# A change to a kernel

A Trainium2 kernel in raw Bass. Each change is traced through the code before it is run; then its result is given, and at the end why.

## The inputs

From the reference program:

~~~python
kernel_name = 'mk_gnn_preln_d4_gnn_r16_f1f02d'
~~~

The reference program's inputs, by name, type and shape:

~~~text
x: float32 [6250, 128]
src: int32 [100000]
dst: int32 [100000]
edge_attr_128: float32 [100000, 128]
edge_type_2: int32 [100000]
edge_type_200: int32 [100000]
L0_gnn_W1: float32 [128, 128]
L0_gnn_W2: float32 [128, 128]
L0_gnn_W3: float32 [128, 128]
L0_gnn_re_attention_weight: float32 [200]
L0_gnn_u: float32 [384]
L0_gnn_en_weight: float32 [128, 128]
L0_gnn_re_weight: float32 [128, 128]
L0_gnn_re_specific_attention: float32 [128]
L1_gnn_W: float32 [128, 128]
L1_gnn_att_src: float32 [8, 16]
L1_gnn_att_dst: float32 [8, 16]
L1_gnn_bias: float32 [128]
L2_gnn_w_self_W: float32 [128, 128]
L2_gnn_w_self_b: float32 [128]
L2_gnn_w_nei_W: float32 [128, 128]
L2_gnn_w_edge_W: float32 [128, 128]
L3_gnn_W_data: float32 [128, 128]
L3_gnn_b_data: float32 [128]
L3_gnn_W_control: float32 [128, 128]
L3_gnn_b_control: float32 [128]
L3_gnn_W_self: float32 [128, 128]
L3_gnn_b_self: float32 [128]
~~~

## The kernel

This version passes the check below. Parts that the changes do not touch are left out, as marked.

~~~python
from contextlib import ExitStack
import concourse.bass as bass
from concourse import mybir
ALU = mybir.AluOpType
ACT = mybir.ActivationFunctionType
F32 = mybir.dt.float32
BF16 = mybir.dt.bfloat16
I32 = mybir.dt.int32
I16 = mybir.dt.int16
AX_X = mybir.AxisListType.X
RMAX = bass.bass_isa.ReduceOp.max
RADD = bass.bass_isa.ReduceOp.add
N = 6250
D = 128
# ... lines 15 to 20 stand in the diff
WN = 256
NT0 = E // 128 + NW
NTL = (E + NW * 142) // 128
NTB = 7
# ... lines 25 to 31 stand in the diff
NC1 = NL1 // 16
LAG0 = GS + 10
LAG1 = 33
class Count:
    def __init__(self, sem):
        self.sem, self.n, self.at = sem, 0, {}
    def one(self, name=None):
        self.n += 1
        if name is not None:
            self.at[name] = self.n
        return 1
def program(nc, x, src, dst, edge_attr_128, edge_type_2, edge_type_200,
# ... lines 44 to 48 left out
    with ctx:
        def sb(name, shape, dt=F32):
            return ctx.enter_context(nc.sbuf_tensor(name, shape, dt))
        def sem(name):
            return ctx.enter_context(nc.semaphore(name))
        def dram(name, shape, dt=F32):
            return nc.dram_tensor(name, shape, dt).ap()
        XS = sb("XS", [128, NT, D])
        HN = sb("HN", [128, NT, 144])
        RA = sb("RA", [128, 6528])
        RB = sb("RB", [128, NW * 292])
        RC = sb("RC", [128, 6528])
# ... lines 61 to 79 left out
        TRI = sb("TRI", [128, 128])
        ONES = sb("ONES", [128, 128])
# ... lines 82 to 90 left out
        ST = sb("ST", [128, 640])
        SI = sb("SI", [128, 64], I32)
        RDEG = sb("RDEG", [128, NT])
        CUM0 = sb("CUM0", [128, NW])
        I16A = sb("I16A", [128, 16], I16)
        PS = [ctx.enter_context(nc.psum_tensor(f"PS{i}", [128, 512], F32)) for i in range(8)]
# ... lines 97 to 101 left out
        REC0 = dram("REC0", (NTB * 128 * 128, 1), I32)
        REC1 = dram("REC1", (E + 128, 1), I32)
        RECX = dram("RECX", (E // 16 + 1, 128), I32)
        RECA = dram("RECA", (E, 2), I32)
        RECB = dram("RECB", (E, 2), I32)
        EA = dram("EA", (E, D))
        TW0 = dram("TW0", (NTB, 128), I16)
        TW1 = dram("TW1", (NTB, 128), I16)
        TBT = dram("TBT", (NTB, 128), I32)
        KFD = dram("KFD", (128, NTB * 128))
        I3D = dram("I3D", (128, NTB * 128), I32)
        ATTD = dram("ATTD", (128, NW * WN))
        (iW1, iW2, iW3, iEN, iRE, iGW, iSS, iNE, iED, iDA, iCO, iSE) = range(12)
        s_const = sem("constants")
# ... lines 116 to 122 stand in the diff
        s_gen_get = [sem(f"gen_get{i}") for i in range(2)]
        s_gen_rows = [sem(f"gen_rows{i}") for i in range(2)]
        s_gen_rec = sem("gen_rec")
        s_v1, s_recx = sem("rec1_stored"), sem("recx_stored")
        s_tput, s_wtab = sem("tables_put"), sem("windows_load")
        s_rr, s_rl = sem("rec_rows"), sem("rec_end")
        s_put = [sem(f"scatter{i}") for i in range(8)]
# ... lines 130 to 160 left out
        s_wtr_t = sem("wtr_t")
        s_attl, s_own_t, own = sem("att_load"), sem("own_t"), Count(sem("own_v"))
# ... lines 163 to 186 stand in the diff
        RR = RC[:, 0:NTB * 128].rearrange("p (b l) -> p b l", l=128)
        RRI = RR.bitcast(I32)
        RL = RC[:, NTB * 128:NTB * 128 + 128].bitcast(I32)
        RLF = RC[:, NTB * 128 + 128:NTB * 128 + 256]
        HNF = HN[:, :, :].rearrange("p a b -> p (a b)")
        KR = [HNF[:, k * 896:(k + 1) * 896].rearrange("p (b l) -> p b l", l=128) for k in range(5)]
        DI1 = HNF[:, 5 * 896:6 * 896].bitcast(I32).rearrange("p (b l) -> p b l", l=128)
        GD = GR[:, 0:32 * 128].rearrange("p (a d) -> p a d", d=128)
        ATT = RB[:, 0:NW * WN]
        ACC = RA[:, 0:NW * WN]
        HF = HN[:, :, 0:128]
        R0 = RC[:, 0:NTB * 128].rearrange("p (b l) -> p b l", l=128)
        K0 = [RC[:, (k + 1) * 896:(k + 2) * 896].rearrange("p (b l) -> p b l", l=128) for k in range(3)]
        DI0 = RC[:, 4 * 896:5 * 896].bitcast(I32).rearrange("p (b l) -> p b l", l=128)
        TYP, KEYA = SC1, SC1
        wsel_s = RC[:, 5 * 896:5 * 896 + 2 * NREL]
        V3R, U3B = RC[:, 5376 + 512:5376 + 640], RC[:, 5376 + 640:5376 + 768]
        RET, V1B = ST[:, 500:628], RC[:, 512:640]
        PB = RB[:, 0:NW * WN]
        S0, QE = SC1, SC2
        MG, FG, ZG = ST[:, 0:80], ST[:, 80:160], ST[:, 160:240]
        GM, SW = ST[:, 240:320], ST[:, 320:352]
        MR = ST[0:1, 352:356]
        junk = RC[:, 0:2 * WN].rearrange("p (a b) -> p a b", b=WN)
# ... lines 211 to 263 left out
        ROW_PASSES = (NTL, NT0, NT0, NT0, NT0, NL1, NTL, NTL)
# ... lines 265 to 267 left out
        before = {}
        for k_ in (ATTR, SUM0, SUM0 + 1, SUM0 + 2, MEAN, TYPED):
            before[k_] = sum(ROW_PASSES[i] for i in before)
        def window(e, regs, tab, t):
            if t % 16 == 0:
                e.load(regs, tab[0:1, t:t + 16])
            return e.snap(regs[t % 16], min_val=0, max_val=NW - 1)
        block = ctx.enter_context(nc.Block())
        @block.vector
        def _(v):
# ... lines 278 to 291 stand in the diff
                v.wait_ge(c.sem, c.n)
                v.tensor_copy(tmp, tot).then_inc(c.sem, c.one())
                if padded:
                    ti = SI[:, 8:8 + nb]
                    v.wait_ge(c.sem, c.n)
                    v.tensor_scalar(ti, tot, 127.0, None, ALU.add).then_inc(c.sem, c.one())
                    v.wait_ge(c.sem, c.n)
                    v.tensor_scalar(ti, ti, 7, None, ALU.arith_shift_right).then_inc(c.sem, c.one())
                    v.wait_ge(c.sem, c.n)
                    v.tensor_copy(tmp, ti).then_inc(c.sem, c.one())
                v.wait_ge(c.sem, c.n)
                v.tensor_tensor_scan(cum, ONES[:, 0:nb], tmp, 0.0, ALU.mult, ALU.add).then_inc(c.sem, c.one())
                v.wait_ge(c.sem, c.n)
                v.tensor_tensor(tmp, cum, tmp, ALU.subtract).then_inc(c.sem, c.one())
                v.wait_ge(c.sem, c.n)
# ... lines 307 to 344 stand in the diff
            own_done(prep)
            v.tensor_tensor(v1, v1, wi, ALU.bitwise_or).then_inc(prep.sem, prep.one())
            own_done(prep)
# ... lines 348 to 389 stand in the diff
                for b in range(1, NW):
                    v.wait_ge(prep.sem, prep.n)
# ... lines 392 to 394 left out
            v.tensor_copy(tf, SI[:, 0:NTB]).then_inc(prep.sem, prep.one())
            windows(cum0, W0F)
            v.tensor_copy(CUM0[:, :], cum0).then_inc(prep.sem, prep.one())
            v.tensor_copy(I16A[:, 0:NTB], W0F).then_inc(prep.sem, prep.one("tw0"))
            tot1, nt1, cum1, st1, sh1 = (ST[:, 384 + 32 * k:384 + 32 * k + NW] for k in range(5))
            v.tensor_scalar(wi, slot(1), 8, None, ALU.arith_shift_right).then_inc(prep.sem, prep.one())
            own_done(prep)
            v.tensor_copy(wk, wi).then_inc(prep.sem, prep.one())
            v.memset(cnt1, 0.0).then_inc(prep.sem, prep.one())
# ... lines 404 to 412 stand in the diff
            v.tensor_tensor_scan(st1, ONES[:, 0:NW], tot1, 0.0, ALU.mult, ALU.add).then_inc(prep.sem, prep.one())
            own_done(prep)
            v.tensor_copy(ti, st1).then_inc(prep.sem, prep.one())
            own_done(prep)
            v.tensor_scalar(ti, ti, 4, 4, ALU.arith_shift_right, ALU.logical_shift_left).then_inc(prep.sem, prep.one())
# ... lines 418 to 421 left out
            v.tensor_tensor(nt1[:, 1:NW], st1[:, 1:NW], al1[:, 0:NW - 1], ALU.subtract).then_inc(prep.sem, prep.one())
# ... lines 423 to 425 left out
            v.tensor_scalar(ti, ti, 7, None, ALU.arith_shift_right).then_inc(prep.sem, prep.one())
# ... lines 427 to 429 left out
            v.tensor_tensor_scan(cum1, ONES[:, 0:NW], nt1, 0.0, ALU.mult, ALU.add).then_inc(prep.sem, prep.one())
# ... lines 431 to 437 left out
            v.tensor_tensor(nt1[:, 1:NW], sh1[:, 1:NW], sh1[:, 0:NW - 1], ALU.subtract).then_inc(prep.sem, prep.one())
# ... lines 439 to 448 left out
            v.tensor_scalar(BTF, BTF, float(E), None, ALU.min).then_inc(prep.sem, prep.one())
            own_done(prep)
            v.tensor_scalar(BTA, BTF, float(LAST), None, ALU.min).then_inc(prep.sem, prep.one())
# ... lines 452 to 456 left out
            v.tensor_copy(I16A[:, 8:8 + NTB], W1F).then_inc(prep.sem, prep.one())
            v.tensor_scalar(BTF, BTF, 0.0625, None, ALU.mult).then_inc(prep.sem, prep.one())
            own_done(prep)
            v.tensor_copy(SI[:, 44:44 + NTB], BTF).then_inc(prep.sem, prep.one())
            v.tensor_copy(SI[:, 52:52 + NTB], BTA).then_inc(prep.sem, prep.one("tb"))
            own_done(prep)
            def decode(di, dst_f, srci, sh, mask):
                if mask is None:
                    v.tensor_scalar(di, srci, sh, None, ALU.arith_shift_right).then_inc(prep.sem, prep.one())
                else:
                    v.tensor_scalar(di, srci, sh, mask, ALU.arith_shift_right, ALU.bitwise_and).then_inc(prep.sem, prep.one())
# ... lines 468 to 470 left out
            v.wait_ge(s_rr, 16 * NTB)
# ... lines 472 to 481 left out
            v.tensor_scalar(RL, RL, 14, None, ALU.arith_shift_right).then_inc(prep.sem, prep.one())
# ... lines 483 to 509 left out
            def wsel(t):
                if t >= 2:
                    v.wait_ge(s_wsel, t - 1)
                v.scalar_tensor_tensor(out=wsel_s[:, (t % 2) * NREL:(t % 2 + 1) * NREL], in0=IOTA[:, 0:NREL],
                                       scalar=TYP[:, t:t + 1], in1=RELB[:, :], op0=ALU.is_equal, op1=ALU.mult,
                                       accum_out=WE0[:, t:t + 1]).then_inc(s_wsel, 1)
# ... lines 516 to 523 left out
            def sum_pass(i, acc, tab, key, weighted=False, choose=False, own_terms=False):
                n, base = ROW_PASSES[i], before[i]
                for t in range(n + 2):
                    if t < n:
# ... lines 528 to 535 left out
                        if t >= 4:
                            v.wait_ge(s_mm, base + t - 3)
# ... lines 538 to 540 left out
                        else:
                            v.tensor_scalar(OH[:, t % 4, :], IOTA[:, :], key[:, t:t + 1], None,
                                            ALU.is_equal).then_inc(s_oh, 1)
                    if t >= 2:
                        k = t - 2
                        w = window(v, regs, tab, k)
                        v.wait_ge(s_mm, base + k + 1)
                        if k:
                            v.wait_ge(s_ad, base + k)
                        sl = acc[:, bass.ds(w * WN, WN)]
                        v.tensor_tensor(sl, sl, PS[k % 4][:, 0:WN], ALU.add).then_inc(s_ad, 1)
                v.wait_ge(s_ad, base + n)
# ... lines 553 to 576 left out
            v.memset(RA[:, NP:NW * WN], 0.0).then_inc(misc.sem, misc.one())
# ... lines 578 to 604 left out
            for g in range(13):
                k0, k1 = 4 * g, min(4 * g + 4, NT)
                v.wait_ge(s_hn, 26 + g + 1)
                for k in range(k0, k1):
                    if k >= 2 and k % 2 == 0:
                        v.wait_ge(s_tq, k)
                    v.scalar_tensor_tensor(out=OH[:, k % 2, 0:128], in0=HN[:, k, 0:128], scalar=1.0, in1=V3R,
                                           op0=ALU.mult, op1=ALU.mult, accum_out=HN[:, k, 128:129]).then_inc(s_tq, 1)
# ... lines 613 to 630 left out
            def score(t):
# ... lines 632 to 634 left out
                v.scalar_tensor_tensor(out=junk[:, t % 2, :], in0=IOTA[:, :], scalar=KEY0[:, t:t + 1],
                                       in1=PB[:, bass.ds(w * WN, WN)], op0=ALU.is_equal, op1=ALU.mult,
                                       accum_out=S0[:, t:t + 1]).then_inc(s_score, 1)
            def group_step(g, k):
# ... lines 639 to 655 left out
                elif k == 5:
                    v.wait_ge(soft.sem, soft.n)
                    v.tensor_reduce(GM[:, g:g + 1], QE[:, sl], AX_X, ALU.max).then_inc(s_gmax, 1)
                elif k == 6:
                    v.wait_ge(s_gmax_t, g + 1)
                    v.tensor_reduce(MR[:, g % 4:g % 4 + 1], PS[4 + g % 2][0:1, 0:128], AX_X, ALU.max).then_inc(s_gm2, 1)
# ... lines 662 to 671 left out
            for t in range(NT0 + GS + LAG0 + 4):
# ... lines 673 to 679 left out
                if 0 <= a < NT0:
                    if a >= 4:
                        v.wait_ge(s_oh0, a - 3)
                    v.tensor_scalar(OHB[:, a % 4, :], IOTAB[:, :], KEY0[:, a:a + 1], None, ALU.is_equal).then_inc(s_ohb, 1)
# ... lines 684 to 702 left out
            v.tensor_reduce(COLS[:, 12:13], ZG[:, 0:NG], AX_X, ALU.add).then_inc(fin0.sem, fin0.one("z"))
# ... lines 704 to 754 left out
            v.memset(RB[:, :], 0.0).then_inc(pre1.sem, pre1.one("sums"))
# ... lines 756 to 789 left out
            def chain_step(c, k):
                E_, G_ = ECH[c % 2], GRP[c % 3]
                fw, bw = F17[c % 2], F17[(c - 1) % 2]
                key = KEY1[0:1, 16 * c:16 * c + 1]
# ... lines 794 to 848 left out
                elif k == 18:
                    v.tensor_scalar(OHR, IOTA[0:1, :], key, None, ALU.is_equal).then_inc(chain.sem, chain.one())
                elif k == 19:
                    v.tensor_scalar(OHN, IOTA[0:1, :], key, None, ALU.not_equal).then_inc(chain.sem, chain.one(("ohr", c)))
# ... lines 853 to 868 left out
                else:
# ... lines 870 to 872 left out
                    v.tensor_copy(ST[:, 576:612], PS[7][:, 416:452]).then_inc(chain.sem, chain.one(("fac", c)))
# ... lines 874 to 892 left out
            for t in range(NL1 + LAG1 + 3):
                if t < NL1:
# ... lines 895 to 897 left out
                    v.tensor_scalar(OBR[:, t % 51, :], IOTAB[:, :], KEY1[:, t:t + 1], None, ALU.is_equal).then_inc(s_ob, 1)
# ... lines 899 to 961 left out
            v.tensor_copy(RC[:, 0:512], PS[4][:, :]).then_inc(post.sem, post.one())
            v.wait_ge(s_wtr_t, 2)
            v.tensor_copy(RC[:, 512:768], PS[5][:, 0:256]).then_inc(post.sem, post.one("wtr"))
# ... lines 965 to 1011 left out
            v.memset(RB[:, NP:NW * WN], 0.0).then_inc(post.sem, post.one())
# ... lines 1013 to 1021 left out
        def _(t_):
            def turn_four(bank, src_of, a, b, s):
                for k in range(a, b):
                    i = t_.transpose(bank[:, (k - a) * 128:(k - a + 1) * 128], src_of(k), IDENT[:, :])
# ... lines 1026 to 1036 stand in the diff
            with t_.If_ne(r_flag, 0):
                for r, nb in enumerate((16, 16, NW)):
# ... lines 1039 to 1048 stand in the diff
            t_.wait_ge(prep.sem, prep.at["rows"])
            columns(KR[3], (0, 1))
            columns(KR[4], (2, 3))
# ... lines 1052 to 1057 left out
            def sum_pass(i, own_terms=False):
                n, base = ROW_PASSES[i], before[i]
                for t in range(n):
                    if own_terms and t % 16 == 8 and t // 16 < NT:
# ... lines 1062 to 1066 left out
                        t_.matmul(PS[5][:, 0:128], RA[:, sl], WTR[0], start=True, stop=False)
                        t_.matmul(PS[5][:, 0:128], ONES[0:1, :], ROWS[0:1, 0:128], start=False, stop=True).then_inc(s_own_t, 1)
                    t_.wait_ge(s_oh, base + t + 1)
                    landed(t_, i, t)
                    if t >= 4:
                        t_.wait_ge(s_ad, base + t - 3)
# ... lines 1073 to 1119 left out
            t_.matmul(PS[5][:, 1:2], ONES[:, :], COLS[:, 8:9], start=True, stop=True).then_inc(s_misc_t, 1)
# ... lines 1121 to 1187 left out
            def chain_step(c, k):
# ... lines 1189 to 1198 left out
                elif k == 3:
                    t_.wait_ge(chain.sem, chain.at[("cf", c)])
                    t_.matmul(PS[7][:, 128:129], CFR, ONES[0:1, 0:1], start=True, stop=True).then_inc(s_ct, 1)
# ... lines 1202 to 1204 left out
                elif k == 5:
                    t_.wait_ge(chain.sem, chain.at[("cb", c)])
                    t_.matmul(PS[7][:, 384:385], CBR, ONES[0:1, 0:1], start=True, stop=True).then_inc(s_ct, 1)
# ... lines 1208 to 1273 left out
            for g in range(8):
                if g < 6:
                    neighbours(g + 1)
                if g:
                    turn_rows(3, g - 1)
                    k0, k1 = span8(g - 1)
                    for k in range(k0, k1):
# ... lines 1281 to 1283 left out
                        t_.matmul(PS[k % 4][:, 0:256], RA[:, k * 128:(k + 1) * 128], RC[:, 3 * 128:5 * 128], start=True, stop=False)
                        t_.matmul(PS[k % 4][:, 0:256], ONES[0:1, :], ROWS[0:1, 128:384], start=False, stop=True).then_inc(s_t3_t, 1)
            t_.wait_ge(s_te, 52)
            t_.wait_ge(s_t3, NT)
            for g in range(13):
# ... lines 1289 to 1291 left out
                t_.matmul(PS[4 + g % 4][:, 0:b - a], WTR[5], RA[:, a:b], start=True, stop=True).then_inc(s_self_t, 1)
            sum_pass(TYPED)
            all_added(TYPED)
            for t in range(NT):
                if t >= 4:
                    t_.wait_ge(s_out_v, t - 3)
# ... lines 1298 to 1306 stand in the diff
                a_.dma_start(COLS[:, k:k + 1], u[k * 128:(k + 1) * 128].rearrange("(p k) -> p k", k=1)).then_inc(s_par, 16)
            a_.dma_start(COLS[:, 3:4], re_att.rearrange("(p k) -> p k", k=1)).then_inc(s_par, 16)
# ... lines 1309 to 1312 left out
            for k, b in enumerate((w_self_b, b_data, b_control, b_self)):
# ... lines 1314 to 1318 left out
            def turned(i, g, to, free=None):
                k0, k1 = span8(g)
                for a, b in fours(k0, k1):
                    q = a // 4
                    a_.wait_ge(s_tr, 13 * i + q + 1)
                    a_.activation(to[:, a * 128:b * 128], PS[6 + q % 2][:, 0:(b - a) * 128], ACT.Relu).then_inc(s_te, 1)
            def relu_rows(i, g):
# ... lines 1326 to 1332 stand in the diff
                if g:
                    turned(0, g - 1, ACC)
                    relu_rows(0, g - 1)
            for layer in range(3):
# ... lines 1337 to 1342 left out
                for g in range(13):
                    a, b = 512 * g, min(512 * g + 512, NW * WN)
# ... lines 1345 to 1347 left out
            for g in range(13):
                a, b = 512 * g, min(512 * g + 512, NW * WN)
                a_.wait_ge(s_pb_t, g + 1)
                a_.activation(PB[:, a:b], PS[g % 4][:, 0:b - a], ACT.Copy).then_inc(s_pb, 1)
            for t in range(NT0 + GS + LAG0 + 4):
                g, r = divmod(t - GS - 8, GS)
                if r == 0 and 0 <= g < NG:
# ... lines 1355 to 1359 left out
                    a_.activation(S0[:, sl], QE[:, sl], ACT.Exp, accum_out=ZG[:, g:g + 1]).then_inc(s_exp, 1)
# ... lines 1361 to 1457 left out
        def _(p):
            def affine(t_, op, fill, pattern, cm, base):
                p.affine_select(out=t_, in_=t_, compare_op=op, fill=fill, base=base, pattern=pattern,
                                channel_multiplier=cm).then_inc(s_const, 1)
            p.memset(IDENT[:, :], 0.0).then_inc(s_const, 1)
            p.memset(TRI[:, :], 0.0).then_inc(s_const, 1)
            p.memset(ONES[:, :], 1.0).then_inc(s_const, 1)
            p.memset(BD[:, :], 1.0).then_inc(s_const, 1)
            p.wait_ge(s_const, 4)
            affine(IDENT[:, :], ALU.not_equal, 1.0, [[-1, 128]], 1, 0)
            affine(TRI[:, :], ALU.is_ge, 1.0, [[-1, 128]], 1, 0)
            affine(BD[:, :], ALU.is_ge, 0.0, [[-16, 8]], 1, 0)
            p.wait_ge(s_const, 7)
            affine(BD[:, :], ALU.is_ge, 0.0, [[16, 8]], -1, 15)
            p.iota(IOI[:, :], pattern=[[1, WN]], base=0, channel_multiplier=0).then_inc(s_const, 1)
            p.iota(SI[:, 0:NTB], pattern=[[128, NTB]], base=0, channel_multiplier=1).then_inc(s_const, 1)
            p.wait_ge(s_const, 9)
            p.tensor_copy(IOTA[:, :], IOI[:, :]).then_inc(s_const, 1)
            p.tensor_copy(IOTAB[:, :], IOI[:, :]).then_inc(s_const, 1)
            p.tensor_copy(IDENTB[:, :], IDENT[:, :]).then_inc(s_const, 1)
            p.memset(XS[:, NT - 1, :], 0.0).then_inc(s_const, 1)
# ... lines 1479 to 1486 stand in the diff
            with p.If_ne(r_flag, 0):
                p.iota(EID, pattern=[[1, EC]], base=0, channel_multiplier=EC).then_inc(s_gen_iota, 1)
                for r in range(3):
                    p.wait_ge(gen.sem, gen.at[f"pos{r}"])
                    for c in range(EC):
                        p.indirect_dma_start(BUFS[r % 2], bass.IndirectOffsetOnAxis(ap=GPI[:, c:c + 1], axis=0), VP[:, c, :],
                                             None).then_inc(s_gen_put, 16)
                p.wait_ge(gen.sem, gen.at["sorted"])
                for b in range(EC // 8):
# ... lines 1496 to 1498 left out
                    for k in range(8):
                        c = b * 8 + k
                        p.indirect_dma_start(GROWS[:, h * 8 + k, :], None, edge_attr_128,
# ... lines 1502 to 1524 stand in the diff
                for t in range(n):
                    if t >= 16:
                        p.wait_ge(s_mm, base + t - 15)
                    p.indirect_dma_start(GD[:, t % 16, :], None, table,
                                         bass.IndirectOffsetOnAxis(ap=idx[:, t:t + 1], axis=0)).then_inc(s_ring[t % 16], 16)
# ... lines 1530 to 1534 left out
            for t in range(NT0):
# ... lines 1536 to 1541 left out
                p.indirect_dma_start(RG0[:, s, :], None, TABQ,
                                     bass.IndirectOffsetOnAxis(ap=IDX0[:, t:t + 1], axis=0)).then_inc(s_ring[t % 16], 16)
            p.wait_ge(fin0.sem, fin0.at["z"])
            p.partition_all_reduce(COLS[:, 13:14], COLS[:, 12:13], 128, RADD).then_inc(s_fin_p, 1)
            p.wait_ge(s_tabg, 16 * 7)
            p.wait_ge(pre1.sem, pre1.at["sums"])
            for t in range(NL1):
# ... lines 1549 to 1552 left out
                p.indirect_dma_start(rows_of(t)[:, 0:136], None, TABG,
                                     bass.IndirectOffsetOnAxis(ap=IDX1[:, t:t + 1], axis=0)).then_inc(s_ring[t % 16], 16)
# ... lines 1555 to 1564 left out
            p.wait_ge(s_tabm[1], 16 * 3)
            p.wait_ge(s_i3l, 16)
# ... lines 1567 to 1576 stand in the diff
            s_.wait_ge(s_const, 16)
            for b in range(NTB):
                s_.dma_start(REC0[b * 16384:(b + 1) * 16384, :].rearrange("(p l) o -> p (l o)", l=128),
# ... lines 1580 to 1591 stand in the diff
                s_.wait_ge(gen.sem, gen.at["sorted"])
                s_.dma_start(REC1[0:E, :].rearrange("(p c) o -> p (c o)", c=EC), GKI).then_inc(s_gen_rec, 16)
                for b in range(EC // 8):
                    h = b % 2
                    s_.wait_ge(s_gen_get[h], 128 * (b // 2 + 1))
                    s_.dma_start(EA.rearrange("(p c) d -> p c d", c=EC)[:, b * 8:b * 8 + 8, :],
                                 GROWS[:, h * 8:h * 8 + 8, :]).then_inc(s_gen_rows[h], 16)
# ... lines 1599 to 1606 stand in the diff
            s_.dma_start(TW0.rearrange("b p -> p b"), I16A[:, 0:NTB], allow_slow_non_contiguous=True).then_inc(s_tput, 16)
            s_.wait_ge(s_tput, 16)
            s_.dma_start(WTAB0[0:1, :], TW0.rearrange("b p -> (b p)").rearrange("(a n) -> a n", a=1)).then_inc(s_wtab, 16)
            s_.wait_ge(prep.sem, prep.at["tb"])
            s_.dma_start(TW1.rearrange("b p -> p b"), I16A[:, 8:8 + NTB], allow_slow_non_contiguous=True).then_inc(s_tput, 16)
            s_.dma_start(TBT.rearrange("b p -> p b"), SI[:, 52:52 + NTB], allow_slow_non_contiguous=True).then_inc(s_tput, 16)
            s_.wait_ge(s_tput, 48)
            s_.dma_start(WTAB1[0:1, :], TW1.rearrange("b p -> (b p)").rearrange("(a n) -> a n", a=1)).then_inc(s_wtab, 16)
            s_.dma_start(RL, REC1[LAST:E, :].rearrange("(a l) o -> a (l o)", a=1).to_broadcast([128, 128])).then_inc(s_rl, 16)
# ... lines 1616 to 1620 left out
            with s_.If_eq(r_flag, 0):
                for t in range(NTL):
# ... lines 1623 to 1629 left out
                    s_.dma_start(GD[:, t % 16, :], edge_attr_128[bass.ds(b, 128), :]).then_inc(s_land[t % 8], 16)
            with s_.Else():
                for t in range(NTL):
# ... lines 1633 to 1639 left out
                    s_.dma_start(GD[:, t % 16, :], EA[bass.ds(b, 128), :]).then_inc(s_land[t % 8], 16)
            s_.wait_ge(s_ad, NTL)
            s_.dma_start(ATTD, ATT).then_inc(s_attd, 16)
            def put_rows(table, src_v, k0, k1, s):
                s_.dma_start(table.rearrange("(t p) d -> p t d", p=128)[:, k0:k1, :], src_v[:, k0:k1, :]).then_inc(s, 16)
# ... lines 1645 to 1652 stand in the diff
                    k0, k1 = span8(g)
                    s_.wait_ge(s_hn, 13 * layer + (k1 - 1) // 4 + 1)
# ... lines 1655 to 1701 left out
    for i, (shape, dtype) in enumerate(_OUTS):
# ... lines 1703 to 1707 left out
~~~

## The check

Each version is built for the chip and then run in the instruction-level simulator with its race detector on. The run must end, and the outputs must be finite and agree with the reference within bounds. A version can fail by a data race, a semaphore race, a deadlock, NaN or inf, wrong values, a read of memory that it has not written, or a refusal by the build. The simulator fills memory that was never written with NaN and refuses most reads of bytes that still belong to an earlier tile.

## Change 1, to the kernel above

~~~diff
--- before.py
+++ after.py
@@ -15,6 +15,11 @@
 E = 100000
 NREL = 200
 EP, EC = 125, 800
+SCOL = 782
+TAILC = E - 127 * SCOL
+CUT = 96
+DUMP = 7 * 16384 - 1
+FAR = 255 << 8
 NT = 49
 NP = NT * 128
 NW = 25
@@ -25,7 +30,7 @@
 BIG = 1.0e30
 PAD = 256 << 21
 LAST = E - 128
-SC_FIRST = 96
+SC_BRANCH, SC_FIRST = 88, 130
 GS = 11
 NG = -(-NT0 // GS)
 NL1 = 816
@@ -116,7 +121,7 @@
         s_src, s_dst, s_next, s_types = sem("src"), sem("dst"), sem("dst_next"), sem("types")
         s_x, s_par, s_pad = sem("x"), sem("params"), sem("pads")
         prep = Count(sem("prep_v"))
-        s_prep_t, s_flag = sem("prep_t"), sem("flag_max")
+        s_prep_t = sem("prep_t")
         s_join = sem("join")
         gen = Count(sem("gen_v"))
         s_gen_iota, s_gen_t, s_gen_load, s_gen_put = sem("gen_iota"), sem("gen_t"), sem("gen_load"), sem("gen_put")
@@ -163,24 +168,28 @@
         s_n3_t, s_n3, s_t3_t, s_t3 = sem("nei_t"), Count(sem("nei_v")), sem("tab3_t"), sem("tab3_a")
         s_bs, s_i3l, s_self_t, s_self = sem("b_self"), sem("i3_load"), sem("self_t"), sem("self_a")
         s_out_t, s_out_v, s_out = sem("out_t"), sem("out_v"), sem("out_put")
-        def edges(ap):
-            return ap.rearrange("(p c) -> p c", c=EC)
+        def load_edges(e, to, ap, s):
+            e.dma_start(to[0:127, :], ap[0:127 * SCOL].rearrange("(p c) -> p c", c=SCOL)).then_inc(s, 16)
+            e.dma_start(to[127:128, 0:TAILC], ap[127 * SCOL:E].rearrange("(p c) -> p c", p=1)).then_inc(s, 16)
         def slot(k, dt=I32):
-            v = RA[0:EP, k * EC:(k + 1) * EC]
+            v = RA[:, k * EC:k * EC + SCOL]
             return v if dt is F32 else v.bitcast(dt)
         def slotb(k, dt=I32):
-            v = RC[0:EP, k * EC:(k + 1) * EC]
+            v = RC[:, k * EC:k * EC + SCOL]
             return v if dt is F32 else v.bitcast(dt)
         work2 = RING[:, 0:6, :].rearrange("p a b -> p (a b)")[:, 0:EC]
         ringf = RING[:, 6:34, :].rearrange("p a b -> p (a b)")
         def rs(k):
+            return ringf[:, k * EC:k * EC + SCOL]
+        def rsg(k):
             return ringf[0:EP, k * EC:(k + 1) * EC]
         posi0, v0, v1 = slotb(4), slotb(5), slot(4)
         FLG = SI[:, 41:42]
+        FIRST = RB[:, 0:NW * CUT]
         BUFS = [RECA, RECB]
-        EID = rs(4).bitcast(I32)
+        EID = rsg(4).bitcast(I32)
         VP = RB[0:EP, 0:2 * EC].bitcast(I32).rearrange("p (c k) -> p c k", k=2)
-        GKI, GPI = rs(3).bitcast(I32), RB[0:EP, 4 * EC:5 * EC].bitcast(I32)
+        GKI, GPI = rsg(3).bitcast(I32), RB[0:EP, 4 * EC:5 * EC].bitcast(I32)
         GROWS = RB[0:EP, 5 * EC:5 * EC + 16 * 128].rearrange("p (a d) -> p a d", d=128)
         tf = ST[:, 320:327]
         cnt1 = ST[:, 352:352 + NW]
@@ -278,14 +287,15 @@
             def own_done(c):
                 if c.n:
                     v.wait_ge(c.sem, c.n)
-            def place(c, key, nb, padded, msk, scn, pos, posi, work, name, t_sem, t_val):
+            def place(c, key, nb, padded, msk, scn, pos, posi, work, name, t_sem, t_val, first=None):
+                ep, ec = key.shape
                 cnt, offs, tmp, tot = (work[:, 32 * k:32 * k + nb] for k in range(4))
                 cum = work[:, 128:128 + nb]
                 v.memset(work[:, :], 0.0).then_inc(c.sem, c.one())
                 for b in range(nb):
                     v.wait_ge(c.sem, c.n)
                     v.tensor_scalar(msk[b % 2], key, float(b), None, ALU.is_equal, ALU.add,
-                                    accum_out=cnt[0:EP, b:b + 1]).then_inc(c.sem, c.one())
+                                    accum_out=cnt[0:ep, b:b + 1]).then_inc(c.sem, c.one())
                 c.at[name + "_counted"] = c.n
                 v.wait_ge(t_sem, t_val + 2)
                 v.tensor_copy(tot, PS[1][:, 0:nb]).then_inc(c.sem, c.one())
@@ -307,38 +317,54 @@
                 v.tensor_scalar(tmp, tmp, 128.0 if padded else 1.0, -1.0, ALU.mult, ALU.add).then_inc(c.sem, c.one())
                 v.wait_ge(c.sem, c.n)
                 v.tensor_tensor(offs, tmp, PS[0][:, 0:nb], ALU.add).then_inc(c.sem, c.one())
+                cut = CUT if first else 0
+                if first:
+                    for b in range(nb):
+                        m, q = msk[b % 2].bitcast(I32)[:, 0:cut], FIRST[:, b * cut:(b + 1) * cut]
+                        v.wait_ge(c.sem, c.n)
+                        v.tensor_scalar(m, key[:, 0:cut], float(b), None, ALU.is_equal).then_inc(c.sem, c.one())
+                        v.wait_ge(c.sem, c.n)
+                        v.tensor_tensor_scan(q, work2[0:ep, 0:cut], m, offs[0:ep, b:b + 1], ALU.mult, ALU.add).then_inc(c.sem, c.one())
+                        v.wait_ge(c.sem, c.n)
+                        v.copy_predicated(pos[:, 0:cut], m, q).then_inc(c.sem, c.one())
+                    v.wait_ge(c.sem, c.n)
+                    v.tensor_copy(posi[:, 0:cut], pos[:, 0:cut]).then_inc(c.sem, c.one(first))
                 for b in range(nb):
-                    m = msk[b % 2].bitcast(I32)
+                    m = msk[b % 2].bitcast(I32)[:, cut:ec]
+                    start = FIRST[:, (b + 1) * cut - 1:(b + 1) * cut] if first else offs[0:ep, b:b + 1]
                     v.wait_ge(c.sem, c.n)
-                    v.tensor_scalar(m, key, float(b), None, ALU.is_equal).then_inc(c.sem, c.one())
+                    v.tensor_scalar(m, key[:, cut:ec], float(b), None, ALU.is_equal).then_inc(c.sem, c.one())
                     v.wait_ge(c.sem, c.n)
-                    v.tensor_tensor_scan(scn, work2[0:EP, :], m, offs[0:EP, b:b + 1], ALU.mult,
-                                         ALU.add).then_inc(c.sem, c.one())
+                    v.tensor_tensor_scan(scn[:, cut:ec], work2[0:ep, cut:ec], m, start, ALU.mult, ALU.add).then_inc(c.sem, c.one())
                     v.wait_ge(c.sem, c.n)
-                    v.copy_predicated(pos, m, scn).then_inc(c.sem, c.one())
+                    v.copy_predicated(pos[:, cut:ec], m, scn[:, cut:ec]).then_inc(c.sem, c.one())
                 v.wait_ge(c.sem, c.n)
-                v.tensor_copy(posi, pos).then_inc(c.sem, c.one(name))
+                v.tensor_copy(posi[:, cut:ec], pos[:, cut:ec]).then_inc(c.sem, c.one(name))
                 return cum
             wk, wscan, pos0, wi = rs(0), rs(1), rs(2), slotb(3)
             msk = [slotb(1, F32), slotb(2, F32)]
+            v.memset(RA[96:128, 0:4 * EC].bitcast(I32).rearrange("p (k c) -> p k c", c=EC)[:, :, TAILC:SCOL],
+                     FAR).then_inc(prep.sem, prep.one())
+            v.memset(slotb(0)[96:128, TAILC - 1:SCOL], FAR).then_inc(prep.sem, prep.one("tails"))
+            v.memset(work2, 1.0).then_inc(prep.sem, prep.one())
+            v.memset(pos0, float(DUMP)).then_inc(prep.sem, prep.one())
+            v.wait_ge(s_src, 32)
+            own_done(prep)
+            v.tensor_scalar(wi, slot(0), 8, None, ALU.arith_shift_right).then_inc(prep.sem, prep.one())
+            own_done(prep)
+            v.tensor_copy(wk, wi).then_inc(prep.sem, prep.one())
+            v.tensor_scalar(v0, slot(0), 255, 21, ALU.bitwise_and, ALU.logical_shift_left).then_inc(prep.sem, prep.one())
+            v.wait_ge(s_dst, 32)
+            own_done(prep)
+            v.tensor_scalar(wi, slot(1), 8, None, ALU.logical_shift_left).then_inc(prep.sem, prep.one())
+            own_done(prep)
+            v.tensor_tensor(v0, v0, wi, ALU.bitwise_or).then_inc(prep.sem, prep.one())
+            v.wait_ge(s_types, 64)
+            own_done(prep)
+            v.tensor_tensor(v0, v0, slot(2), ALU.bitwise_or).then_inc(prep.sem, prep.one("v0"))
             v.wait_ge(s_const, 16)
-            v.memset(work2, 1.0).then_inc(prep.sem, prep.one())
-            v.wait_ge(s_src, 16)
-            v.tensor_scalar(wi, slot(0), 8, None, ALU.arith_shift_right).then_inc(prep.sem, prep.one())
-            own_done(prep)
-            v.tensor_copy(wk, wi).then_inc(prep.sem, prep.one())
-            v.memset(pos0, 0.0).then_inc(prep.sem, prep.one())
-            own_done(prep)
-            cum0 = place(prep, wk, NW, True, msk, wscan, pos0, posi0, ST[:, 0:160], "pos", s_prep_t, 0)
-            own_done(prep)
-            v.tensor_scalar(v0, slot(0), 255, 21, ALU.bitwise_and, ALU.logical_shift_left).then_inc(prep.sem, prep.one())
-            v.wait_ge(s_dst, 16)
-            v.tensor_scalar(wi, slot(1), 8, None, ALU.logical_shift_left).then_inc(prep.sem, prep.one())
-            own_done(prep)
-            v.tensor_tensor(v0, v0, wi, ALU.bitwise_or).then_inc(prep.sem, prep.one())
-            v.wait_ge(s_types, 32)
-            own_done(prep)
-            v.tensor_tensor(v0, v0, slot(2), ALU.bitwise_or).then_inc(prep.sem, prep.one("v0"))
+            own_done(prep)
+            cum0 = place(prep, wk, NW, True, msk, wscan, pos0, posi0, ST[:, 0:160], "pos", s_prep_t, 0, first="pos_first")
             own_done(prep)
             v.tensor_scalar(wi, slot(3), 0.0, None, ALU.not_equal).then_inc(prep.sem, prep.one())
             v.tensor_scalar(v1, slot(1), 14, None, ALU.logical_shift_left).then_inc(prep.sem, prep.one())
@@ -348,42 +374,42 @@
             v.tensor_scalar(wi, slot(0), 1, None, ALU.logical_shift_left).then_inc(prep.sem, prep.one())
             own_done(prep)
             v.tensor_tensor(v1, v1, wi, ALU.bitwise_or).then_inc(prep.sem, prep.one("v1"))
-            v.wait_ge(s_next, 48)
+            v.wait_ge(s_next, 32)
             own_done(prep)
             v.tensor_tensor(wi, slotb(0), slot(1), ALU.is_lt).then_inc(prep.sem, prep.one())
-            v.memset(ST[:, 620:621], 0.0).then_inc(prep.sem, prep.one())
-            own_done(prep)
-            v.tensor_reduce(ST[0:EP, 620:621], wi, AX_X, ALU.max).then_inc(prep.sem, prep.one("flag_max"))
-            v.wait_ge(s_flag, 1)
-            v.tensor_copy(FLG, ST[:, 621:622]).then_inc(prep.sem, prep.one("flag"))
+            own_done(prep)
+            v.tensor_reduce(ST[:, 620:621], wi, AX_X, ALU.max).then_inc(prep.sem, prep.one("flag_max"))
+            v.wait_ge(s_prep_t, 3)
+            v.tensor_copy(FLG, PS[3][:, 0:1]).then_inc(prep.sem, prep.one("flag"))
             own_done(prep)
             r_flag = v.alloc_register("flag_v")
             v.load([r_flag], FLG[0:1, 0:1])
             with v.If_ne(r_flag, 0):
                 g_msk = [RB[0:EP, 2 * EC:3 * EC], RB[0:EP, 3 * EC:4 * EC]]
                 v.wait_ge(s_gen_iota, 1)
-                v.tensor_copy(VP[:, :, 0], v1).then_inc(gen.sem, gen.one())
+                v.wait_ge(s_gen_load, 16)
+                v.tensor_copy(VP[:, :, 0], GKI).then_inc(gen.sem, gen.one())
                 v.tensor_copy(VP[:, :, 1], EID).then_inc(gen.sem, gen.one("vp"))
                 for r, (sh, nb) in enumerate(((14, 16), (18, 16), (22, NW))):
                     if r:
-                        v.wait_ge(s_gen_load, 16 * r)
+                        v.wait_ge(s_gen_load, 16 * r + 16)
                     own_done(gen)
                     v.tensor_scalar(GKI, VP[:, :, 0], sh, None, ALU.arith_shift_right).then_inc(gen.sem, gen.one())
                     if nb == 16:
                         own_done(gen)
                         v.tensor_scalar(GKI, GKI, 15, None, ALU.bitwise_and).then_inc(gen.sem, gen.one())
                     own_done(gen)
-                    v.tensor_copy(rs(0), GKI).then_inc(gen.sem, gen.one())
-                    v.memset(rs(2), 0.0).then_inc(gen.sem, gen.one())
+                    v.tensor_copy(rsg(0), GKI).then_inc(gen.sem, gen.one())
+                    v.memset(rsg(2), 0.0).then_inc(gen.sem, gen.one())
                     own_done(gen)
-                    place(gen, rs(0), nb, False, g_msk, rs(1), rs(2), GPI, ST[:, 160:320], f"pos{r}", s_gen_t, 2 * r)
-                v.wait_ge(s_gen_load, 48)
+                    place(gen, rsg(0), nb, False, g_msk, rsg(1), rsg(2), GPI, ST[:, 160:320], f"pos{r}", s_gen_t, 2 * r)
+                v.wait_ge(s_gen_load, 64)
                 own_done(gen)
                 v.tensor_copy(GKI, VP[:, :, 0]).then_inc(gen.sem, gen.one())
                 v.tensor_copy(GPI, VP[:, :, 1]).then_inc(gen.sem, gen.one("sorted"))
                 own_done(gen)
-            v.sem_inc(s_join, 1)
-            v.wait_ge(s_join, 4)
+                v.sem_inc(s_join, 1)
+                v.wait_ge(s_join, 4)
             W0F, W1F = ST[:, 328:335], ST[:, 336:343]
             def windows(cum, wout):
                 v.memset(wout, 0.0).then_inc(prep.sem, prep.one())
@@ -404,9 +430,9 @@
             for b in range(NW):
                 v.wait_ge(prep.sem, prep.n)
                 v.tensor_scalar(msk[0], wk, float(b), None, ALU.is_equal, ALU.add,
-                                accum_out=cnt1[0:EP, b:b + 1]).then_inc(prep.sem, prep.one())
+                                accum_out=cnt1[:, b:b + 1]).then_inc(prep.sem, prep.one())
             prep.at["cnt1"] = prep.n
-            v.wait_ge(s_prep_t, 3)
+            v.wait_ge(s_prep_t, 4)
             v.tensor_copy(tot1, PS[2][:, 0:NW]).then_inc(prep.sem, prep.one())
             ti, al1 = SI[:, 8:8 + NW], ST[:, 592:592 + NW]
             own_done(prep)
@@ -1026,11 +1052,14 @@
                     if k == b - 1:
                         i.then_inc(s, 1)
             def totals(counts, s):
-                t_.matmul(PS[0][:, 0:counts.shape[1]], TRI[0:EP, :], counts, start=True, stop=True).then_inc(s, 1)
-                t_.matmul(PS[1][:, 0:counts.shape[1]], ONES[0:EP, :], counts, start=True, stop=True).then_inc(s, 1)
+                ep, nb = counts.shape
+                t_.matmul(PS[0][:, 0:nb], TRI[0:ep, :], counts, start=True, stop=True).then_inc(s, 1)
+                t_.matmul(PS[1][:, 0:nb], ONES[0:ep, :], counts, start=True, stop=True).then_inc(s, 1)
             t_.wait_ge(s_const, 16)
             t_.wait_ge(prep.sem, prep.at["pos_counted"])
-            totals(ST[0:EP, 0:NW], s_prep_t)
+            totals(ST[:, 0:NW], s_prep_t)
+            t_.wait_ge(prep.sem, prep.at["flag_max"])
+            t_.matmul(PS[3][:, 0:1], ONES[:, :], ST[:, 620:621], start=True, stop=True).then_inc(s_prep_t, 1)
             t_.wait_ge(prep.sem, prep.at["flag"])
             r_flag = t_.alloc_register("flag_t")
             t_.load([r_flag], FLG[0:1, 0:1])
@@ -1039,10 +1068,10 @@
                     t_.wait_ge(gen.sem, gen.at[f"pos{r}_counted"])
                     totals(ST[0:EP, 160:160 + nb], s_gen_t)
                 t_.wait_ge(s_gen_t, 6)
-            t_.sem_inc(s_join, 1)
-            t_.wait_ge(s_join, 4)
+                t_.sem_inc(s_join, 1)
+                t_.wait_ge(s_join, 4)
             t_.wait_ge(prep.sem, prep.at["cnt1"])
-            t_.matmul(PS[2][:, 0:NW], ONES[0:EP, :], cnt1[0:EP, :], start=True, stop=True).then_inc(s_prep_t, 1)
+            t_.matmul(PS[2][:, 0:NW], ONES[:, :], cnt1[:, :], start=True, stop=True).then_inc(s_prep_t, 1)
             def columns(rows, banks):
                 for half, (a, b) in enumerate(((0, 4), (4, NTB))):
                     turn_four(PS[banks[half]], lambda k: rows[:, k, :], a, b, s_col_t)
@@ -1298,9 +1327,9 @@
                 t_.transpose(PS[t % 4][:, 0:128], AG[:, t * 128:(t + 1) * 128], IDENT[:, :]).then_inc(s_out_t, 1)
         @block.scalar
         def _(a_):
-            a_.dma_start(slotb(0)[0:124, :], dst[1:1 + 124 * EC].rearrange("(p c) -> p c", c=EC)).then_inc(s_next, 16)
-            a_.dma_start(slotb(0)[124:125, 0:EC - 1], dst[1 + 124 * EC:E].rearrange("(p c) -> p c", p=1)).then_inc(s_next, 16)
-            a_.dma_start(slotb(0)[124:125, EC - 1:EC], dst[E - 1:E].rearrange("(p c) -> p c", p=1)).then_inc(s_next, 16)
+            a_.wait_ge(prep.sem, prep.at["tails"])
+            a_.dma_start(slotb(0)[0:127, :], dst[1:1 + 127 * SCOL].rearrange("(p c) -> p c", c=SCOL)).then_inc(s_next, 16)
+            a_.dma_start(slotb(0)[127:128, 0:TAILC - 1], dst[1 + 127 * SCOL:E].rearrange("(p c) -> p c", p=1)).then_inc(s_next, 16)
             for i, w in enumerate((W1, W2, W3, en_w, re_w, gW, w_self_W, w_nei_W, w_edge_W, W_data, W_control, W_self)):
                 a_.dma_start(WT[:, i, :], w).then_inc(s_par, 16)
             for k in range(3):
@@ -1326,7 +1355,7 @@
                 k0, k1 = span8(g)
                 a_.wait_ge(s_tr, 13 * i + (k1 - 1) // 4 + 1)
                 a_.activation(HN[:, k0:k1, 0:128], HN[:, k0:k1, 0:128], ACT.Relu).then_inc(s_rel, 1)
-            a_.wait_ge(s_v1, 16)
+            a_.wait_ge(s_v1, 32)
             for g in range(8):
                 if g < 7:
                     root(0, g)
@@ -1479,8 +1508,15 @@
             p.memset(SC2[:, :].bitcast(I32), PAD).then_inc(s_const, 1)
             p.wait_ge(s_const, 15)
             p.memset(SC2[0:1, 128:256].bitcast(I32), 8191 << 14).then_inc(s_const, 1)
-            p.wait_ge(prep.sem, prep.at["flag_max"])
-            p.partition_all_reduce(ST[:, 621:622], ST[:, 620:621], 128, RMAX).then_inc(s_flag, 1)
+            def scatter(c):
+                if c >= 8:
+                    p.wait_ge(s_put[c % 8], 16 * (c // 8))
+                p.indirect_dma_start(REC0, bass.IndirectOffsetOnAxis(ap=posi0[:, c:c + 1], axis=0), v0[:, c:c + 1],
+                                     None).then_inc(s_put[c % 8], 16)
+            p.wait_ge(prep.sem, prep.at["pos_first"])
+            p.wait_ge(s_pad, 16 * (NTB + 1))
+            for c in range(SC_BRANCH):
+                scatter(c)
             p.wait_ge(prep.sem, prep.at["flag"])
             r_flag = p.alloc_register("flag_p")
             p.load([r_flag], FLG[0:1, 0:1])
@@ -1502,23 +1538,18 @@
                                              bass.IndirectOffsetOnAxis(ap=GPI[:, c:c + 1], axis=0)).then_inc(s_gen_get[h], 16)
                 p.wait_ge(s_gen_rows[0], 16 * (EC // 16))
                 p.wait_ge(s_gen_rows[1], 16 * (EC // 16))
-            p.sem_inc(s_join, 1)
-            p.wait_ge(s_join, 4)
-            def scatter(c):
-                if c >= 8:
-                    p.wait_ge(s_put[c % 8], 16 * (c // 8))
-                p.indirect_dma_start(REC0, bass.IndirectOffsetOnAxis(ap=posi0[:, c:c + 1], axis=0), v0[:, c:c + 1],
-                                     None).then_inc(s_put[c % 8], 16)
-            p.wait_ge(prep.sem, prep.at["v0"])
-            p.wait_ge(s_pad, 16 * (NTB + 1))
-            for c in range(SC_FIRST):
+                p.sem_inc(s_join, 1)
+                p.wait_ge(s_join, 4)
+            for c in range(SC_BRANCH, SC_FIRST):
+                if c == CUT:
+                    p.wait_ge(prep.sem, prep.at["pos"])
                 scatter(c)
             p.wait_ge(s_recx, 16)
             p.wait_ge(prep.sem, prep.at["tb"])
             for b in range(NTB):
                 p.indirect_dma_start(RRI[:, b, :], None, RECX,
                                      bass.IndirectOffsetOnAxis(ap=SI[:, 44 + b:45 + b], axis=0)).then_inc(s_rr, 16)
-            for c in range(SC_FIRST, EC):
+            for c in range(SC_FIRST, SCOL):
                 scatter(c)
             def gathers(i, table, idx):
                 n, base = ROW_PASSES[i], before[i]
@@ -1567,10 +1598,11 @@
             gathers(TYPED, TAB3, IDX0)
         @block.sync
         def _(s_):
-            s_.dma_start(slot(0), edges(src)).then_inc(s_src, 16)
-            s_.dma_start(slot(1), edges(dst)).then_inc(s_dst, 16)
-            s_.dma_start(slot(2), edges(edge_type_200)).then_inc(s_types, 16)
-            s_.dma_start(slot(3), edges(edge_type_2)).then_inc(s_types, 16)
+            s_.wait_ge(prep.sem, prep.at["tails"])
+            load_edges(s_, slot(0), src, s_src)
+            load_edges(s_, slot(1), dst, s_dst)
+            load_edges(s_, slot(2), edge_type_200, s_types)
+            load_edges(s_, slot(3), edge_type_2, s_types)
             s_.dma_start(XS[:, 0:NT - 1, :], x[0:48 * 128, :].rearrange("(t p) d -> p t d", p=128)).then_inc(s_x, 16)
             s_.wait_ge(s_const, 14)
             s_.dma_start(XS[0:N - 48 * 128, NT - 1, :], x[48 * 128:N, :]).then_inc(s_x, 16)
@@ -1580,12 +1612,14 @@
                              SC2[:, 256:384].bitcast(I32)).then_inc(s_pad, 16)
             s_.dma_start(REC1[E:E + 128, :].rearrange("(a l) o -> a (l o)", a=1), SC2[0:1, 128:256].bitcast(I32)).then_inc(s_pad, 16)
             s_.wait_ge(prep.sem, prep.at["v1"])
-            s_.dma_start(REC1[0:E, :].rearrange("(p c) o -> p (c o)", c=EC), v1).then_inc(s_v1, 16)
+            s_.dma_start(REC1[0:127 * SCOL, :].rearrange("(p c) o -> p (c o)", c=SCOL), v1[0:127, :]).then_inc(s_v1, 16)
+            s_.dma_start(REC1[127 * SCOL:E, :].rearrange("(p c) o -> p (c o)", p=1), v1[127:128, 0:TAILC]).then_inc(s_v1, 16)
             s_.wait_ge(prep.sem, prep.at["flag"])
-            s_.wait_ge(s_v1, 16)
+            s_.wait_ge(s_v1, 32)
             r_flag = s_.alloc_register("flag_s")
             s_.load([r_flag], FLG[0:1, 0:1])
             with s_.If_ne(r_flag, 0):
+                s_.dma_start(GKI, REC1[0:E, :].rearrange("(p c) o -> p (c o)", c=EC)).then_inc(s_gen_load, 16)
                 for r in range(3):
                     s_.wait_ge(s_gen_put, 16 * EC * (r + 1))
                     s_.dma_start(VP, BUFS[r % 2].rearrange("(p c) k -> p c k", c=EC)).then_inc(s_gen_load, 16)
@@ -1599,8 +1633,8 @@
                 s_.wait_ge(s_gen_rows[0], 16 * (EC // 16))
                 s_.wait_ge(s_gen_rows[1], 16 * (EC // 16))
                 s_.wait_ge(s_gen_rec, 16)
-            s_.sem_inc(s_join, 1)
-            s_.wait_ge(s_join, 4)
+                s_.sem_inc(s_join, 1)
+                s_.wait_ge(s_join, 4)
             s_.wait_ge(s_pad, 16 * (NTB + 1))
             s_.dma_start(RECX, bass.AP(REC1.tensor, 0, [[16, E // 16 + 1], [1, 128]])).then_inc(s_recx, 16)
             s_.wait_ge(prep.sem, prep.at["tw0"])
@@ -1645,8 +1679,8 @@
             for g in range(7):
                 s_.wait_ge(s_rel, g + 1)
                 put_rows(TAB[0], HF, *span8(g), s_tab[0])
-            for r in s_put:
-                s_.wait_ge(r, 16 * (EC // 8))
+            for i, r in enumerate(s_put):
+                s_.wait_ge(r, 16 * ((SCOL - i + 7) // 8))
             s_.dma_start(R0.bitcast(I32), REC0.rearrange("(b p l) o -> p b (l o)", p=128, l=128)).then_inc(s_rec0, 16)
             for layer in range(2):
                 for g in range(7):
~~~

### Trace

1. Hunks in order.
 - Constants: SCOL=782, TAILC=100000-127*782=686, CUT=96, DUMP=114687, FAR=65280; SC_BRANCH=88, SC_FIRST=130.
 - Semaphores: `s_flag` goes.
 - Views: `slot`, `slotb` and `rs` become 128 x 782 (stride 800); `rsg` keeps 125 x 800; FIRST is RB[:,0:2400].
 - `place`: shapes from the key, plus an early pass over columns 0..95.
 - Vector prep: tail memsets, v0 before `place`, flag from PS[3]; the gen branch reads GKI; the join moves inside the If.
 - cnt1: 128 partitions, `s_prep_t` 4.
 - Tensor: 128-row totals, flag matmul.
 - Scalar: waits "tails"; `s_next` 32; `s_v1` 32.
 - Pool: all-reduce removed, scatters 0..87 before the branch, then 88..129, then to 781.
 - Sync: split loads, REC1 in two pieces, GKI load, `s_put` totals per semaphore.

2. Are all input bytes written? Slots 0..3: 127 rows of 782 by DMA, row 127 columns 0..685 by DMA, 686..781 by the memset on rows 96..127. `slotb(0)`: dst[99315:100000] is 685 elements, equal to TAILC-1, and the memset covers 685..781. Rows 96..126 are written twice, but both DMA issuers first run `wait_ge(prep.sem, prep.at["tails"])`, count 2, which needs both memsets. The full-partition reads of `wi`, `wk` and `v0` are covered.

3. Tail values. FAR>>8 = 255 matches no window below 25, so neither `place` nor cnt1 counts it. For the flag, the last real column compares FAR < dst, false, and the padding compares FAR < FAR, false. v1's tail, 255<<22, stays below 2^31 and is not stored, since the second REC1 DMA takes `v1[127:128, 0:TAILC]`. The flag is unharmed.

4. Vector order before `place`. `wi` from slot 0, `own_done`, then `wk` copy and v0. `wait_ge(s_dst, 32)` and `own_done` precede the second write of `wi`, so the copy has read it. Both DMAs of each load are counted: 32, 32, and 64 for two types. `wait_ge(s_const, 16)` comes before `place` touches ONES or needs TRI; the memsets of work2 and pos0 use no constant.

5. `place` by hand. b=0: mask of columns 0..95 into msk[0], scan into FIRST[:,0:96] from offs[:,0], predicated copy. b=12 uses FIRST[:,1152:1248], b=24 ends at 2400, inside RB's 7300. Each op waits `c.n`. In the second loop `start` is FIRST column 96b+95, the running state after column 95, so the scan over 96..781 continues exactly. In gen, `first=None` gives cut 0, ec 800, start offs: the old computation. Mask int view, fp32 scan and pointer scalar all start at partition 0, so no two inputs sit in different quadrants.

6. Does partition-major order survive? Partition p now holds edges 782p..782p+781, still consecutive, so positions equal the old ones. The totals use TRI and ONES at 128 rows with 128 count rows; no leftover 125 appears outside gen.

7. `s_prep_t`: totals give 1 and 2, the flag matmul 3, cnt1 4. Vector waits 2, 3, 4. Could PS[3] collide? The matmul waits "flag_max", Vector reads after 3, and `columns(KR[4], (2, 3))` follows "rows", later than the flag copy. The sum of at most 128 ones is nonzero exactly when any row is set. The Trainium skill's TensorE page gives K=128, and one column fits one bank, so the operand is legal.

8. Deadlock? Pool waits "pos_first" and `s_pad` before "flag". "pos_first" needs the loads (Sync, after "tails"), totals (Tensor, after "pos_counted") and constants (Pool, already issued). The pads are issued by Sync before it waits "v1". "flag" needs `s_next` from Scalar, which waits only "tails". No cycle.

9. Join removal for flag 0. Sync still waits `s_v1` 32 and `s_pad` before RECX. Tensor still waits "cnt1", so transposes that release Scalar's `turned` writes into RA come after the last read of slot 1. GD loads follow "tb", which follows cnt1's last read of `wk`. For flag 1, the four engines each add one and wait 4 inside their If; the same FLG word steers all.

10. Gen. GKI is loaded from REC1 after `s_v1` 32; Vector waits `s_gen_load` 16 before copying. Reloads are waited at 32, 48, 64, each after the puts that depend on the earlier wait, so no other increment can stand in. VP overwrites FIRST only after `place` ended, by `own_done`. GKI in `rsg(3)`, 2400..3199, lies past pos0 (1600..2381).

11. Pool scatters. Columns 0..87 read posi0 written before "pos_first", with v0 finished earlier on the same count; Vector then writes columns 96..781, other bytes. c=96 waits "pos". At the end, `s_put[0]` counts 98 scatters: (782+7)//8=98; `s_put[6]` counts 97: (776+7)//8=97. R0 loads after these.

12. DUMP. For c from 686 to 781, partition 127 keeps pos0 = DUMP, so each such scatter writes REC0 element 114687. Within one DMA it is named once. Across DMAs, scatter c waits only for c-8, so up to eight writes to that word may be in flight unordered, for example c=686 and c=687. The Trainium skill's DMA page says nothing orders DMAs across engines. Does this hurt values? Each writes the same word: (FAR&255)<<21 is 0, OR FAR<<8, OR FAR. Element 114687 belongs to tile 895, and NT0 = 781+25 = 806, so no pass takes it. Values are safe; formally it is an unordered write-write pair of identical data. Whether the detector resolves indirect destinations to elements is not shown by any line. The base kernel's eight unordered scatters into REC0 show that it does not charge whole-tensor overlap.

13. Weighing. Shapes, counts, waits and tail values all close. The single exposure is step 12: the repeated dump word, which a detector following run-time indices would report as a race. The values are harmless, and all scatters finish before REC0 is read through the `s_put` totals. The early scatter, the riskiest new read, is closed by `p.wait_ge(prep.sem, prep.at["pos_first"])`. A pass is the more likely forecast, with a data race on REC0 as the alternative.

Verdict before the run: it passes the check (chance of passing: 69 in 100).

### Result

The version failed with a data race.

~~~text
RaceCondition: Single-core race (core 0)
WRITE(REC0) without proper synchronization with prior op WRITE(REC0) that updates scatter6 to 1376, but this WRITE only waited on scatter6 >= 1360. Both are SDMA packets (numbered per (queue, engine) ring, over the whole run, in the order their producers registered them): prior is packet #693 on SWDGE queue 0 (qPoolDynamic) engine 15; current is packet #694 on SWDGE queue 0 (qPoolDynamic) engine 15: same ring (engine 15), but no packet from #693 up to (not including) #694 carries DMB or WB, and a bit on the later packet itself orders nothing before it. Remedy: DMB or WB on the earlier packet ( [cut]
Prior Instruction I-180462 :  PL DMACopy out=[dt.int32@REC0_set:[[1, 114688], [1, 1]]] in=[dt.int32@RC_set+4686:[[6528, 128], [1, 1]], dt.int32@RC_set+3886:[[6528, 128], [1, 1]], R[Pool_last_index_180460]] queue=qPoolDynamic mode=Copy oob_is_err=True cce_op=AluOpType.bypass single_packet=False ant_dge_precooked=False  update:S[scatter6]+=16
Current Instruction I-180466 :  PL DMACopy out=[dt.int32@REC0_set:[[1, 114688], [1, 1]]] in=[dt.int32@RC_set+4687:[[6528, 128], [1, 1]], dt.int32@RC_set+3887:[[6528, 128], [1, 1]], R[Pool_last_index_180464]] queue=qPoolDynamic mode=Copy oob_is_err=True cce_op=AluOpType.bypass single_packet=False ant_dge_precooked=False  update:S[scatter7]+=16
~~~

## Trying a fix

Step 12 found this race. Prior is I-180462, scatter6 to 1376, c=686 (`posi0` word 3886); current is I-180466, c=687 (3887). Packets #693 and #694 share ring 15. The repair tried here stops partition 127's tail columns from writing DUMP; narrowing the scatter needs no new waits.

~~~diff
--- before.py
+++ after.py
@@ -1512,5 +1512,6 @@
                 if c >= 8:
                     p.wait_ge(s_put[c % 8], 16 * (c // 8))
-                p.indirect_dma_start(REC0, bass.IndirectOffsetOnAxis(ap=posi0[:, c:c + 1], axis=0), v0[:, c:c + 1],
+                rows = 127 if c >= TAILC else 128
+                p.indirect_dma_start(REC0, bass.IndirectOffsetOnAxis(ap=posi0[0:rows, c:c + 1], axis=0), v0[0:rows, c:c + 1],
                                      None).then_inc(s_put[c % 8], 16)
             p.wait_ge(prep.sem, prep.at["pos_first"])
~~~

Columns 0 to 685 scatter 128 real edges and columns 686 to 781 scatter 127, exactly 100000 in all, each to its own slot; the dump word keeps its pad. Each DMA still adds 16, so the `s_put` totals hold. A scatter over 127 partitions spreads differently over engines, but the base scattered 125. The main risk is a later fault in left-out lines that the early stop hid. Chance of passing: 84 in 100.

The patched version passed the check.

The run confirms that narrowing the scatter clears the race, and it shows no second fault behind it; the patched version was not run on a chip. The patch cures the fault: partition 127 no longer writes in columns 686 to 781, and no wait is added. By the same rule, spare destinations that differ, or a wait between the padding scatters, would also have removed the pair; dropping the writes is not the only repair. `DUMP` still fills `pos0`, but no scatter uses it. Hunks that no run tested alone are not proven.

## Why change 1 failed

The deciding rule is in the message and in the Trainium skill's DMA page: writes of two DMAs are not ordered by sharing an engine and queue. `scatter(c)` waits only for the scatter eight columns earlier. Before the change, 125 * 800 slots held exactly the 100000 edges, each with its own position, so scatters in flight together never met on a word.

On a chip, every padding write carries the same word, (65280<<8)|65280, in a place that no pass takes, so by the code only the checker objects (not run).

The trace in hindsight. Step 12 named the exact pair, 686 and 687, then let it go: "Values are safe; formally it is an unordered write-write pair of identical data." It left open whether the detector resolves indirect destinations, although the check lists a data race as a failure in itself.

Its last inference gave no reason for comfort. The base kernel also has up to eight unordered scatters into REC0, and passes, but its destinations are distinct and it has no padding. A detector that does not charge whole-tensor overlap there either ignores indirect destinations or follows them to elements; in the second case it sees the shared word, and the result shows that it does. With the pair already found, step 13 should not have ranked a pass as the likelier outcome.

Step 3 gave the tail of `v1` as 255<<22 and left out two terms: with `slot(0)` shifted left by 1 and the 1 from `slot(3)`, it is (255<<22)|(255<<9)|1. That is still below 2^31 and is not stored, so the slip did not decide the result.

To carry over. When a reshaped scatter gains padding lanes, leave those lanes out, order their writes with waits, or check that their destinations differ across every DMA that may be in flight together; a shared dump word is an unordered write pair to this race detector even when the data are equal.
